# A change to a kernel

A Trainium2 kernel in raw Bass for eight cores. Each change is traced through the code before it is run; then its result is given, and at the end why.

## The inputs

The reference program's inputs, by name, type and shape, before any split over the cores:

~~~text
L0_attn_x: float32 [4, 512, 512]
L0_attn_Wqk_w: float32 [128, 512]
L0_attn_Wqk_b: float32 [128]
L0_attn_Wv_w: float32 [64, 512]
L0_attn_Wv_b: float32 [64]
L0_attn_Wo_w: float32 [512, 64]
L0_attn_Wo_b: float32 [512]
L0_ffn_base_W: float32 [512, 512]
L0_ffn_base_b: float32 [512]
L0_ffn_router_W: float32 [15, 512]
L0_ffn_router_b: float32 [15]
L0_ffn_A: float32 [8, 16, 512]
L0_ffn_B: float32 [8, 512, 16]
L0_ffn_expert_map: int32 [15]
L0_c: float32 [4, 512]
L0_wmod: float32 [512, 3072]
L1_attn_wq: float32 [512, 512]
L1_attn_wk: float32 [512, 128]
L1_attn_wv: float32 [512, 128]
L1_attn_wo: float32 [512, 512]
L1_ffn_W: float32 [512, 512]
L1_ffn_b: float32 [512]
L1_ffn_Wq: float32 [256, 512]
L1_ffn_Wk: float32 [256, 512]
L1_ffn_A: float32 [8, 16, 512]
L1_ffn_Bm: float32 [8, 512, 16]
L1_c: float32 [4, 512]
L1_wmod: float32 [512, 3072]
~~~

## The kernel

This version passes the check below. Parts that the changes do not touch are left out, as marked.

~~~python
import concourse.bass as bass
from concourse import mybir
from contextlib import ExitStack
F32 = mybir.dt.float32
F32R = mybir.dt.float32r
BF16 = mybir.dt.bfloat16
I32 = mybir.dt.int32
ALU = mybir.AluOpType
ACT = mybir.ActivationFunctionType
AX = mybir.AxisListType
CORES = 8
P = 128
D = 512
N = 512
TT = N // P
CH = D // P
OWN = P // 2
NQ = TT * OWN
UT = NQ // P
# ... lines 20 to 23 left out
NMAP = 15
E, R, DK = 8, 16, 32
# ... lines 26 to 32 stand in the diff
STEPS = 4
BLK = 32
STACK = 3 * BLK
JW = 4
HALF = P // 2
# ... lines 38 to 47 stand in the diff
UNIT1 = [(k, kt, pr, n_pr) for kt, pr, n_pr in KM1 for k in range(2)]
NU = len(UNIT1)
# ... lines 50 to 64 stand in the diff
        at[u] = free.pop(0)
        used.append((u, h // HEADS, kt))
        if h % HEADS == HEADS - 1:
            done = [n for n, g, k in used if g == h // HEADS and k == kt]
            used = [e for e in used if e[0] not in done]
            free += [at[n] for n in done]
    return at
SLOT0 = slots0()
def waits0():
    holder, waits = {}, {}
    for u, (h, kt) in enumerate(ORDER0):
        if SLOT0[u] in holder:
            g, k = ORDER0[holder[SLOT0[u]]]
            waits[u] = TT * (g // HEADS) + k
# ... lines 79 to 89 stand in the diff
NORM1 = {16: 0, 28: 1, 40: 2}
RAW1 = {14: 0, 26: 1, 38: 2}
BACK1 = 32
# ... lines 93 to 99 stand in the diff
        n, r = jobs.get(bank, 0), reads_done.get(bank, 0)
        table[job] = (bank, n, r, r + reads)
        jobs[bank], reads_done[bank] = n + 1, r + reads
    add("mod0.0", "A"), add("mod0.1", "T")
    for c, bank in enumerate(("X0", "X1", "X2", "K0")):
        add(f"t0.{c}", bank)
    add("qk0", "K1", 2), add("v0", "K2", 2)
    add("sq0.0", "T"), add("sk0.0", "K1"), add("sk0.1", "K0"), add("sq0.1", "K2")
# ... lines 108 to 117 stand in the diff
    for j, bank in enumerate(("X0", "K1")):
        add(f"ob0.{j}", bank)
    add("mod1.0", "T"), add("mod1.1", "T")
    for q, bank in enumerate(("X1", "X2", "K2", "A")):
        add(f"y0.{q}", bank)
    for c, bank in enumerate(("X0", "K0", "K1", "X1")):
        add(f"t1.{c}", bank)
    add("ar0.0", "X2", 2), add("ar0.1", "K2", 2)
    for q, bank in enumerate(("A", "K1", "K0", "X0")):
        add(f"y1.{q}", bank)
    add("w1", "X1")
    for c, bank in enumerate(("X2", "K2", "X1", "A")):
# ... lines 130 to 146 left out
        bank = ("A", "X2")[quad % 2]
# ... lines 148 to 151 left out
    for u, bank in enumerate(("X0", "X1")):
        add(f"nt1.3.{u}", bank, 2)
    for u, bank in enumerate(("A", "K2")):
        add(f"ob1.1.{u}", bank)
    add("y2.0", "K0"), add("y2.1", "K1")
    add("t3.0", "K2", 2), add("t3.1", "A", 2)
    add("ar1", "X2"), add("s0", "T", 2), add("s1", "X0", 2)
# ... lines 159 to 165 stand in the diff
GATES = (2, 5)
MOD_JOBS = [f"gate{layer}.{GATES.index(kind)}" if kind in GATES else f"mod{layer}.{kind}"
            for layer in range(2) for kind in MOD_ORDER[layer]]
BANKS = ["X0", "X1", "X2", "K0", "K1", "K2", "T", "A"]
def build(nc, t):
    with ExitStack() as ctx:
# ... lines 172 to 176 left out
        xq = sb("xq", [P, UT, D])
        hT = sb("hT", [P, CH, N])
        hTR = sb("hTR", [P, CH, N], F32R)
        hTL = sb("hTL", [P, CH, N], F32R)
        QS = sb("QS", [P, STEPS, REP // 2, TT, 2 * OWN], F32R)
        KS = sb("KS", [P, STEPS, N], F32R)
        PR = sb("PR", [P, 2, PRW])
        strips = sb("strips", [P, TT, KV, STRIP])
# ... lines 185 to 187 left out
        wmod = sb("wmod", [P, RING, CH, D])
        wsum = sb("wsum", [P, 2, D])
        wqk0 = sb("wqk0", [P, CH, P])
        wv0 = sb("wv0", [P, CH, H0 * HD0])
        wo0 = sb("wo0", [H0 * HD0 + 1, D])
# ... lines 193 to 196 left out
        wv1 = sb("wv1", [P, CH, P])
        wq1 = sb("wq1", [P, CH, D])
        wo1 = sb("wo1", [P, CH, D])
# ... lines 200 to 202 left out
        bv = sb("bv", [P, H0 * HD0])
# ... lines 204 to 212 left out
        ident = sb("ident", [P, P])
        identr = sb("identr", [P, P], F32R)
# ... lines 215 to 217 left out
        zeros = sb("zeros", [P, CH])
# ... lines 219 to 227 left out
        silu = sb("silu", [P, 2 * CH])
        modc = sb("modc", [P, 2, 6, CH])
        gsign = sb("gsign", [P, D], BF16)
        gate = sb("gate", [P, 2, D])
# ... lines 232 to 237 left out
        mcol = sb("mcol", [P, 2, 2, 8])
        mpad = sb("mpad", [P, 2, TT, P], F32R)
# ... lines 240 to 251 left out
        QS0 = QS[:, :, :, :, :].rearrange("p g r t n -> p (g r t n)")[:, 0:2 * N].rearrange("p (s n) -> p s n", s=2)
        KS0 = KS[:, 0:2, :]
        part_hi, part_lo = hTR[:, 3, :], hTL[:, 3, :]
# ... lines 255 to 260 left out
        raw0, raw1 = [w[:, :, :].rearrange("p c n -> p (c n)") for w in (wqk0, wv1)]
        oT0 = oT1[0:H0 * HD0 + 1, 0:2, :].rearrange("p a n -> p (a n)")
        hw = oT1[:, 0:2, :].rearrange("p a (t n) -> p (a t) n", t=2)
        hwT = oT1[:, 2:4, :].rearrange("p a (t n) -> p (a t) n", t=2)
        ps = {k: ctx.enter_context(nc.psum_tensor(k, [P, 512], F32)) for k in BANKS}
# ... lines 266 to 272 stand in the diff
        s_init = sem("init")
        s_const = sem("const")
        s_part, s_rows, s_silub = sem("ones_part"), sem("ones_rows"), sem("silu_spread")
        s_silu_e, s_silu = sem("silu_e"), sem("silu")
        s_fours, s_gstep, s_gate = sem("fours_set"), sem("gate_step"), sem("gate_bounded")
        s_wog, s_wg, s_bg = sem("wo_gated"), sem("w_gated"), sem("bias_gated")
# ... lines 279 to 284 left out
        s_mhi, s_mlo = sem("max_high"), sem("max_low")
        s_pv = sem("values_done")
        s_hhi, s_hlo = sem("h_high"), sem("h_low")
# ... lines 288 to 294 stand in the diff
            else:
                eng.wait_ge(s_pv, 2 * TT - 1 + p // TT * (TT - 1) + p % TT + 1 if layer else p + 1)
        def bank(job):
            return ps[JOBS[job][0]]
        def free(eng, job):
            b, _, r, _ = JOBS[job]
            if r:
                eng.wait_ge(read[b], r)
        def filled(eng, job):
            b, n, _, _ = JOBS[job]
            eng.wait_ge(full[b], n + 1)
        def drained(eng, job, short=0):
            b, _, _, r = JOBS[job]
            eng.wait_ge(read[b], r - short)
        def fill(job):
            return full[JOBS[job][0]]
        def drain(job):
            return read[JOBS[job][0]]
# ... lines 313 to 316 left out
        XN_AT = [sum(XN_TILES[:p]) for p in range(5)]
        HT_AT = {1: 0, 3: CH}
        def column_parts(u):
# ... lines 320 to 325 stand in the diff
            def chunks(w):
                return w.rearrange("(c p) n -> p c n", p=P)
            def row_to_all(dst, v, s):
                sp.dma_start(dst, v.rearrange("(a n) -> a n", a=1).to_broadcast([P, v.shape[0]])).then_inc(s, 16)
            def load_mod(layer, i):
                n = 6 * layer + i
                kind = MOD_ORDER[layer][i]
                if n < CHUNKED:
                    for c in range(CH):
# ... lines 335 to 341 stand in the diff
                sp.dma_start(wmod[:, n % RING, :, :], chunks(t[f"wmod{layer}"])[:, :, kind * D:(kind + 1) * D])\
                    .then_inc(ld_mod[n % RING], 16)
            sp.dma_start(c_in[:, :], t["c"]).then_inc(ld["c"], 16)
            sp.dma_start(consts[:, :], t["consts"]).then_inc(ld["consts"], 16)
            for q in range(TT):
                sp.dma_start(x[:, q, :], t["x"][q * P:(q + 1) * P, :]).then_inc(ld[f"x{q}"], 16)
# ... lines 348 to 358 stand in the diff
            sp.dma_start(wB[:, :], t["wB0"]).then_inc(ld["ffn0"], 16)
            row_to_all(bias[:, :], t["bbase"], ld["ffn0"])
            row_to_all(brout[:, :], t["brout"], ld["ffn0"])
            row_to_all(emap[:, :], t["emap"], ld["maps"])
            sp.dma_start(maskq[:, :], t["maskq"]).then_inc(ld["masks"], 16)
            load_mod(0, 5)
# ... lines 365 to 378 stand in the diff
            row_to_all(bias[:, :], t["b1"], ld["bias1"])
            filled(sp, "y1.3")
            sp.dma_start(wB[:, :], t["wB1"]).then_inc(ld["b1"], 16)
            for q in range(TT):
                drained(sp, f"y1.{q}")
            for odd in range(2):
                sp.dma_start(xq[odd * OWN:(odd + 1) * OWN, :, :], x[0:OWN, odd::2, :]).then_inc(ld["xq"], 16)
            load_mod(1, 5)
            filled(sp, "q1.1")
            sp.dma_start(wQK[:, :, :], chunks(t["wQK1"])).then_inc(ld["wqk1"], 16)
            filled(sp, "k1")
            sp.dma_start(wA1[:, :, :], chunks(t["wA1"])).then_inc(ld["a1"], 16)
            for u in range(UT):
                parts = column_parts(u)
                for i, part in enumerate(parts):
                    drained(sp, f"y3.{u}", len(parts) - 1 - i)
                    sp.dma_start(t["out"][u * P:(u + 1) * P, part], xq[:, u, part]).then_inc(ld["out"], 16)
            sp.wait_ge(ld["out"], 16 * (UT + 1))
        @block.gpsimd
        def _(gp):
# ... lines 399 to 417 left out
            def deviation(p, q):
                n = LN_AT[p] + q
                gp.wait_ge(s_stats, n + 1)
                gp.tensor_tensor(vareps[:, q:q + 1], mv[:, q, 1:2], epscol[:, :], ALU.add).then_inc(s_var, 1)
                gp.wait_ge(s_var, n + 1)
                gp.tensor_tensor(rstd[:, q:q + 1], vareps[:, q:q + 1], half[:, :], ALU.pow).then_inc(s_rstd, 1)
                if q == XN_TILES[p]:
                    return
                gp.wait_ge(s_rstd, n + 1)
                gp.tensor_scalar(shifts[:, q:q + 1], mv[:, q, 0:1], rstd[:, q:q + 1], -1.0, ALU.mult, ALU.mult).then_inc(s_shift, 1)
            def gated(w, which, s):
                gp.tensor_tensor(w, w, gate[0:w.shape[0], which, :], ALU.mult).then_inc(s, 1)
            def gated_bias():
                gp.tensor_tensor(gbias[:, :], bias[:, :], gate[:, 1, :], ALU.mult).then_inc(s_bg, 1)
# ... lines 432 to 441 left out
            for a in (1, 2, PICK_HI + 2):
                gp.tensor_copy(pick1[:, :, a:a + 5:4, :], ident[:, :].rearrange("p (i k d) -> p i k d", k=2, d=HD1)).then_inc(s_folded, 1)
            for a in range(2):
                gp.tensor_tensor(folded[:, a, :], ident[:, 0:OWN], ident[:, OWN:P], ALU.add).then_inc(s_folded, 1)
            gp.wait_ge(ld["maps"], 16)
            gp.tensor_copy(emapf[:, :], emap[:, :]).then_inc(s_emap, 1)
# ... lines 448 to 467 stand in the diff
            def low_parts(p, lo, hi, src):
                for c in range(CH):
                    gp.wait_ge(s_hhi, HT_AT[p] + c + 1)
                    gp.tensor_tensor(lo[:, c, :], src[:, c, :], hi[:, c, :].bitcast(F32), ALU.subtract).then_inc(s_hlo, 1)
            low_parts(1, hTL, hTR, hT)
# ... lines 473 to 479 left out
            gp.wait_ge(ld["wqk1"], 16)
# ... lines 481 to 483 left out
            gp.wait_ge(s_gate, 3)
            gp.wait_ge(ld["wo1"], 16 * 4)
# ... lines 486 to 518 left out
        def _(act):
            def modulation(layer, kind):
                job = f"mod{layer}.{kind}"
                filled(act, job)
                act.activation(modc[:, layer, kind, :], bank(job)[:, 0:CH], ACT.Identity, bias=ones[:, 0:1] if kind % 3 else 0.0)\
                    .then_inc(drain(job), 1)
            def modulated(p, c):
                shift, scale = modulated_scale(p // 2, p)
                scale_made(act, p)
                filled(act, f"t{p}.{c}")
                act.activation(hT[:, c, :], bank(f"t{p}.{c}")[:, :], ACT.Identity,
                               scale=scale[:, c:c + 1], bias=shift[:, c:c + 1]).then_inc(drain(f"t{p}.{c}"), 1)
# ... lines 531 to 543 left out
            def copy(dst, job, src):
                act.activation(dst, src, ACT.Copy).then_inc(drain(job), 1)
            def key_stack(layer, job, dst):
                filled(act, job)
                act.activation(dst, bank(job)[:, :], ACT.Identity, bias=ones_rows[:, layer:layer + 1]).then_inc(drain(job), 1)
            act.wait_ge(ld["c"], 16)
            act.activation(c_e[:, :], c_in[:, :], ACT.Exp, scale=-1.0).then_inc(s_silu_e, 1)
            normalised(0, x)
            modulation(0, 0)
            modulation(0, 1)
            for c in (0, 2):
                modulated(0, c)
            filled(act, "qk0")
            act.activation(part_hi, bank("qk0")[:, :], ACT.Identity, bias=bqk).then_inc(drain("qk0"), 1)
# ... lines 558 to 579 stand in the diff
                copy(raw0[:, half], "pv0", bank("pv0")[:, half])
            modulation(0, 3)
            for j in range(2):
                half = slice(j * N // 2, (j + 1) * N // 2)
# ... lines 584 to 590 left out
            act.activation(lg[:, :, 0:NMAP], lg[:, :, 0:NMAP], ACT.Exp).then_inc(s_ex, 1)
# ... lines 592 to 638 left out
            for u in range(UNITS1):
                k, kt, pr, n_pr = UNIT1[u % NU]
# ... lines 641 to 673 left out
        def _(dve):
# ... lines 675 to 687 left out
            def norm(p, tokens, jobs):
                for q in range(LN_TILES[p]):
                    src = tokens[:, q, :]
                    if q in BY_PE.get(p, ()):
                        filled(dve, jobs[q])
                        src = bank(jobs[q])[:, :]
                    elif jobs:
                        if p == 2:
                            dve.wait_ge(s_xb, q + 1)
                        residual(tokens[:, q, :], jobs[q])
                        drained(dve, jobs[q])
                    else:
                        dve.wait_ge(ld[f"x{q}"], 16)
                    statistics(p, q, src)
                if q < XN_TILES[p]:
                    return
                dve.wait_ge(s_rstd, LN_AT[p] + q + 1)
                dve.tensor_scalar(xn[:, q, :], tokens[:, q, :], mv[:, q, 0:1], rstd[:, q:q + 1], ALU.subtract, ALU.mult)\
                    .then_inc(s_xn_last, 1)
            def modulated(p, c, src, dst, job):
                shift, scale = modulated_scale(p // 2, p)
                scale_made(dve, p)
                filled(dve, job)
                dve.tensor_scalar(dst, src, scale[:, c:c + 1], shift[:, c:c + 1], ALU.mult, ALU.add).then_inc(drain(job), 1)
            def maxima_split(n, high, low, m, before):
                if before:
                    filled(dve, before)
                dve.tensor_tensor(high, m, m, ALU.max).then_inc(s_mhi, 1)
                dve.wait_ge(s_mhi, n + 1)
                dve.tensor_tensor(low, m, high.bitcast(F32), ALU.subtract).then_inc(s_mlo, 1)
            def mod_part(layer, kind, c):
                n = 6 * layer + MOD_ORDER[layer].index(kind)
                if n < CHUNKED:
                    dve.wait_ge(ld_first[n][c], 16)
                elif c == 0:
# ... lines 723 to 729 stand in the diff
                    dve.tensor_scalar(wsum[:, turn % 2, :], w, f, None, ALU.mult).then_inc(s_mstep, 1)
                else:
                    dve.wait_ge(s_mstep, (turn - 1) * (CH - 1) + c)
                    dve.scalar_tensor_tensor(out=wsum[:, turn % 2, :], in0=w, scalar=f, in1=wsum[:, turn % 2, :], op0=ALU.mult,
                                             op1=ALU.add).then_inc(s_mstep if c < CH - 1 else s_msum, 1)
# ... lines 735 to 742 stand in the diff
                    dve.wait_ge((s_wog, s_bg)[which], 1)
                if n:
                    dve.wait_ge(s_gate, n)
                dve.tensor_scalar(gsign[:, :], bank(job)[:, :], 0.0, 0.5, ALU.is_ge, ALU.subtract).then_inc(s_gstep, 1)
                dve.wait_ge(s_gstep, n + 1)
                dve.tensor_tensor(g, bank(job)[:, :], gsign[:, :], ALU.mult).then_inc(drain(job), 1)
                drained(dve, job)
                dve.scalar_tensor_tensor(out=g, in0=g, scalar=2 * GATE_MIN, in1=gsign[:, :], op0=ALU.max, op1=ALU.mult)\
                    .then_inc(s_gate, 1)
            dve.wait_ge(s_silu_e, 1)
            dve.tensor_scalar(c_e[:, :], c_e[:, :], 1.0, None, ALU.add).then_inc(s_silu, 1)
            dve.wait_ge(s_silu, 1)
            dve.reciprocal(c_e[:, :], c_e[:, :]).then_inc(s_silu, 1)
            dve.wait_ge(s_silu, 2)
            dve.tensor_tensor(silu[:, :], c_in[:, :], c_e[:, :], ALU.mult).then_inc(s_silu, 1)
            dve.memset(fours[:, :], 4.0).then_inc(s_fours, 1)
            dve.memset(oT0[H0 * HD0:H0 * HD0 + 1, :], 1.0).then_inc(s_const, 1)
            def spread(layer):
# ... lines 761 to 772 stand in the diff
                rows = ident[:, :].rearrange("p (j n) -> p j n", j=heads)[:, :, at:at + 2]
# ... lines 774 to 780 stand in the diff
            filled(dve, "qk0")
            drained(dve, "qk0", 1)
            dve.scalar_tensor_tensor(out=part_lo, in0=bank("qk0")[:, :], scalar=bqk, in1=part_hi.bitcast(F32),
# ... lines 784 to 795 stand in the diff
                filled(dve, job)
                dve.tensor_reduce(mcol[:, h // 2 % 2, h % 2, qt:qt + 1], bank(job)[:, :], AX.X, ALU.max, negate=True)\
                    .then_inc(drain(job), 1)
                if n == TT:
                    filled(dve, "v0")
                    dve.wait_ge(ld["bv"], 16)
                    dve.wait_ge(s_init, 9)
                    for part in range(2):
                        heads = slice(HEADS * part, HEADS * (part + 1))
                        dve.tensor_tensor(strips[:, :, heads, part * HD0:(part + 1) * HD0],
# ... lines 806 to 821 stand in the diff
            dve.tensor_tensor(onehot[:, :, :], emapf[:, None, :].to_broadcast([P, E, NMAP]),
                              eids[:, :, None].to_broadcast([P, E, NMAP]), ALU.is_equal).then_inc(s_onehot, 1)
            dve.wait_ge(s_onehot, 1)
            dve.tensor_tensor(onehot[:, :, :], onehot[:, :, :], onehot[:, :, :], ALU.add).then_inc(s_onehot, 1)
            def sums_inverted(job, rec, sums_at, reads):
                filled(dve, job)
                dve.reciprocal(rec, sums_at).then_inc(drain(job), 1)
                drained(dve, job, reads)
            for j in range(2):
# ... lines 831 to 834 left out
                for i in range(2):
                    b = slice(HEADS * i, HEADS * (i + 1))
                    dve.tensor_tensor(on[:, 2 * j, i * HALF:(i + 1) * HALF].rearrange("p (s j d) -> p s j d", s=2, d=HD0),
                                      src[:, b, 0:SUMS].rearrange("p j (s d) -> p s j d", s=2),
                                      rec[:, b, :].rearrange("p j s -> p s j")[:, :, :, None].to_broadcast([P, 2, HEADS, HD0]), ALU.mult)\
                        .then_inc(drain(job), 1)
# ... lines 841 to 896 left out
            def normalised1(quad, job, first, blocks):
                if quad == 2:
                    filled(dve, "ob1.0")
                turn = (quad + first // 2) % 2
# ... lines 901 to 904 left out
                dve.tensor_tensor(dst, src[:, :, :, 0:HD1], rec[:, :, :, None].to_broadcast([P, 2 * blocks, 2, HD1]), ALU.mult)\
                    .then_inc(drain(job), 1)
            nq = len(QM1)
            dve.wait_ge(s_init, 23)
            for n in range(STEPS * nq):
# ... lines 910 to 913 left out
                for tq in ts:
                    w = (tq + 1) * P
                    at = pr * TT + tq
                    dve.tensor_reduce(mcol[:, g % 2, k, at:at + 1], bank(job)[:, o:o + w], AX.X, ALU.max, negate=True)\
                        .then_inc(drain(job), 1)
                    o += w
                if n == 13:
                    low_part("q1.1", qp_lo[:, 2:4, :], qp_hi[:, 2:4, :])
                if n % (nq // 2) == nq // 2 - 1:
# ... lines 923 to 936 stand in the diff
            for j in range(UT):
                normalised1(3, f"nt1.3.{j}", j * TT // UT, TT // UT)
            dve.wait_ge(ld["xq"], 32)
            norm(3, xq, [f"y2.{u}" for u in range(UT)])
# ... lines 941 to 943 left out
            for c in range(CH):
                drained(dve, f"t3.{c % 2}")
                dve.tensor_copy(h3R[:, c, :], hT[:, c, 0:NQ]).then_inc(s_hhi, 1)
            for u in range(UT):
                drained(dve, f"s{u}", 1)
                dve.tensor_tensor(qk[:, u, :], bank(f"s{u}")[:, E * DK:2 * E * DK], qs[:, u, :], ALU.mult)\
                    .then_inc(drain(f"s{u}"), 1)
# ... lines 951 to 960 left out
            dve.tensor_tensor(hw[:, 0:UT, :].rearrange("p t (e r) -> p (t e) r", e=E),
                              bank("ar1")[:, 0:UT * E * R].rearrange("p (u r) -> p u r", r=R),
                              wexp[:, 0:UT, :].rearrange("p t e -> p (t e)")[:, :, None].to_broadcast([P, UT * E, R]),
                              ALU.mult).then_inc(drain("ar1"), 1)
            for u in range(UT):
                dve.wait_ge(s_xb, TT + u + 1)
                filled(dve, f"y3.{u}")
                for part in column_parts(u):
                    dve.tensor_tensor(xq[:, u, part], xq[:, u, part], bank(f"y3.{u}")[:, part], ALU.add).then_inc(drain(f"y3.{u}"), 1)
        @block.tensor
        def _(pe):
# ... lines 972 to 1002 stand in the diff
                if c == 0:
                    pe.wait_ge(s_silub, CH * (layer + 1))
                    pe.wait_ge(ld_mod[n % RING], 16 * ((n - CHUNKED) // RING + 1))
                    free(pe, job)
# ... lines 1007 to 1013 stand in the diff
                else:
                    pe.wait_ge(s_xn_last, p)
            def keep_clock(job, products):
                free(pe, job)
                for _ in range(products):
                    pe.matmul(bank(job)[:, 0:P], ident[:, :], ident[:, :], start=True, stop=True)
            def turned(p):
                for q in range(TT):
                    keep_clock(IDLE[p][0], IDLE[p][1][q])
                    tile_normalised(p, q)
                    for c in range(CH):
                        job = f"t{p}.{c}"
                        if q == 0:
                            free(pe, job)
# ... lines 1028 to 1035 stand in the diff
                return [pick1[:, i, a:a + 8, :].rearrange("p a d -> p (a d)") for a in at]
            def stack_high(cols, picks, hi, start=True):
# ... lines 1038 to 1040 left out
            def stack(cols, picks, hi, lo, start=True, stop=True):
                stack_high(cols, picks, hi, start)
                return stack_low(cols, picks, lo, stop)
            def query_stack0(g):
                job = f"sq0.{g}"
                free(pe, job)
                stack(bank(job)[:, :], picks0(0, g), part_hi, part_lo).then_inc(fill(job), 1)
            def key_stack(layer, g):
                job = f"sk{layer}.{g}"
                free(pe, job)
                stack(bank(job)[:, :], picks1(g, K_HI, K_LO) if layer else picks0(1, g), part_hi, part_lo).then_inc(fill(job), 1)
            def query_rows1(job, g, i, alone):
                free(pe, job)
                drained(pe, f"q1.{g // 2}")
                for r in (2 * i, 2 * i + 1):
                    mm = stack(bank(job)[:, (r % 2) * NQ:(r % 2 + 1) * NQ], picks1(r, Q_HI, Q_LO), qp_hi[:, g, :], qp_lo[:, g, :],
                               start=alone or r == 2 * i, stop=alone)
                return mm
            def query_stack1(g, i):
# ... lines 1060 to 1066 stand in the diff
                    drained(pe, f"sq0.{g}")
# ... lines 1068 to 1087 stand in the diff
            def values0(g, kt):
                first, last = g == 0 and kt == 0, g == 1 and kt == TT - 1
                if first:
                    drained(pe, "v0")
                    pe.wait_ge(s_init, 11)
                    free(pe, "pv0")
# ... lines 1094 to 1110 stand in the diff
                mm = pe.matmul(bank("qk0")[:, :], wqk0[:, c, :], hT[:, c, :], start=(c == 0), stop=(c == CH - 1))
            mm.then_inc(fill("qk0"), 1)
# ... lines 1113 to 1118 stand in the diff
                                   start=(c == 0), stop=(c == CH - 1))
# ... lines 1120 to 1160 stand in the diff
                for q in range(2):
                    mm = pe.transpose(bank(f"nt0.{j}")[:, q * P:(q + 1) * P], raw0[:, (2 * j + q) * P:(2 * j + q + 1) * P], ident[:, :])
                mm.then_inc(fill(f"nt0.{j}"), 1)
            modulation(0, 4)
            for j in range(2):
# ... lines 1166 to 1170 left out
                mm.then_inc(fill(f"ob0.{j}"), 1)
            pe.wait_ge(s_wog, 1)
            for q in range(TT):
# ... lines 1174 to 1178 left out
                pe.matmul(bank(job)[:, :], oT0[:, q * P:(q + 1) * P], wo0[:, :], start=q not in BY_PE[1], stop=True)\
                    .then_inc(fill(job), 1)
# ... lines 1181 to 1265 left out
            def query_major1(n):
                g, (k, pr, ts) = n // nq, QM1[n % nq]
                job = f"x1.{n}"
                rows, masked = slice(k * HALF, k * HALF + MAX1), slice(k * HALF, (k + 1) * HALF)
# ... lines 1270 to 1276 left out
                for tq in ts:
                    w = (tq + 1) * P
                    pe.matmul(bank(job)[:, o:o + w], QS[rows, g, pr, tq, :], KS[rows, g, 0:w], start=True, stop=False)
                    mm = pe.matmul(bank(job)[:, o + tq * P:o + w], folded[masked, :, :].rearrange("p a n -> p (a n)"), maskb[masked, :],
                                   start=False, stop=True)
                    o += w
                mm.then_inc(fill(job), 1)
# ... lines 1284 to 1290 stand in the diff
                mm.then_inc(fill(job), 1)
            def key_major1(u):
                g, i = u // NU, u % NU
                k, kt, pr, n_pr = UNIT1[i]
                rows = slice(k * HALF, (k + 1) * HALF)
# ... lines 1296 to 1301 left out
                pe.matmul(dst[:, :, 0, :].rearrange("p r (a n) -> p r a n", a=2), maskb[rows, :],
                          folded[rows, None, :, :].to_broadcast([HALF, n_pr, 2, OWN]), start=False, stop=True).then_inc(fill(job), 1)
# ... lines 1304 to 1425 left out
def kernel(**inputs):
# ... lines 1427 to 1460 left out
    for core in range(CORES):
        b, side = core // 2, core % 2
# ... lines 1463 to 1479 left out
    return np.stack(samples, axis=0)
~~~

## The check

Each version is built for the chip and then run in the instruction-level simulator with its race detector on. The run must end, and the outputs must be finite and agree with the reference within bounds. A version can fail by a data race, a semaphore race, a deadlock, NaN or inf, wrong values, a read of memory that it has not written, or a refusal by the build. The simulator fills memory that was never written with NaN and refuses most reads of bytes that still belong to an earlier tile. The race detector takes semaphore waits and drains, with what follows from them, as order. Queue order serves between TensorE's matmuls and transposes, except in the row-tile case below; on another engine it does not order a compute instruction's write after an earlier compute instruction's read, whatever the distance. It also counts as data races, when nothing orders them, two engines on one PSUM bank and 32-partition quadrant, reads included; two matmuls from different row tiles of one tiling mode into one bank and quadrant; and two Pool instructions in which different Q7 cores both read or both write the same 16 partitions, the cores being counted from each operand's start partition. A wait on an engine's compute instruction covers its earlier compute instructions. Most reads of SBUF or PSUM bytes last written under another tensor's name are refused, padding included.

## Change 1, to the kernel above

~~~diff
--- before.py
+++ after.py
@@ -26,7 +26,6 @@
 LORA_SCALE0 = 2.0
 RING = 4
 CHUNKED = 2
-DIRECT = (0,)
 WIDE = (2, 3, 8, 9)
 H0, HD0 = 8, 8
 KV, REP, HD1 = 8, 4, 16
@@ -38,10 +37,11 @@
 STRIP = 32
 SUMS = 16
 SLOTS = 10
+SLOTS0 = 18
 K_HI, Q_HI, Q_LO, K_LO = 0, 1, 9, 11
 PICK_HI, PICK_LO = 9, 10
 HEADS = 4
-MAX0, MAX1 = 3 * HD0, 3 * HD1
+MAX0, MAX1 = 0, 3 * HD1
 KW = [NQ - OWN * kt for kt in range(TT)]
 PRW = REP * sum(KW)
 KM1 = [(0, 0, 1), (1, 0, 1), (0, 1, 1), (1, 1, 1), (2, 0, 2), (3, 0, 2)]
@@ -50,15 +50,11 @@
 UNITS1 = STEPS * NU
 QM1 = [(k, pr, ts) for pr in range(2) for ts in ((3,), (2, 0), (1,)) for k in range(2)]
 UNITS0 = H0 * TT
-ORDER0 = [(4 * g + j, kt) for g in range(2) for j in range(2) for kt in range(TT)]
-ORDER0 = [(4 * g + h, kt) for g in range(2) for part in ([(j, kt) for j in range(2) for kt in range(TT)],
-                                                        [(2 + j, kt) for kt in range(TT) for j in range(2)]) for h, kt in part]
-MX0 = [(0, 0, 1), (0, 1, 1), (0, 2, 2), (1, 0, 2), (1, 2, 2)]
-MX0_BEFORE = {2: 1, 7: 2, 14: 3, 22: 4}
-MX0_FROM = {0: 0, 4: 1, 8: 2, 16: 3, 24: 4}
+ORDER0 = [(h, kt) for h in range(H0) for kt in range(TT)]
+LEAD0 = 6
 LAG = 2
 def slots0():
-    free, at, used, ready = list(range(SLOTS)), {}, [], []
+    free, at, used, ready = list(range(SLOTS0)), {}, [], []
     for u, (h, kt) in enumerate(ORDER0):
         if not free:
             free, ready = ready, []
@@ -79,11 +75,10 @@
         holder[SLOT0[u]] = u
     return waits
 WAIT0 = waits0()
-PV_AT0 = {ORDER0.index((4 * g + 3, kt)): (g, kt) for g in range(2) for kt in range(TT)}
+PV_AT0 = {14: (0, 0), 16: (0, 1), 18: (0, 2), 20: (0, 3), 29: (1, 0), 30: (1, 1), 31: (1, 2), 32: (1, 3)}
 PV_AT1 = {5: 0, 7: 1, 9: 2, 11: 3}
-GATE0_LEAD = {1: 0, 3: 1, 4: 2, 5: 3}
-GATE0_UNITS = {19: 0, 20: 1, 21: 2, 22: 3}
-GATE0_DVE = 10
+GATE0_UNITS = {26: 0, 27: 1, 28: 2, 29: 3}
+GATE0_DVE = 3
 GATE1_LEAD = {2: 0, 4: 1, 6: 2, 7: 3}
 GATE1_UNITS = {33: 0, 34: 1, 35: 2, 36: 3}
 GATE1_DVE = 18
@@ -93,7 +88,7 @@
 BETWEEN1 = [(0, "q", 2), (1, "q", 3), (2, "mx", 0, 1), (4, "sk", 1, 2), (5, "sq", 2, 0), (6, "sq", 2, 1),
             (9, "mx", 1, 0), (10, "sk", 1, 3), (11, "sq", 3, 0), (12, "sq", 3, 1), (14, "mx", 1, 1), (21, "mx", 2, 0), (26, "mx", 2, 1),
             (33, "mx", 3, 0), (38, "mx", 3, 1), (43, "mod", 1, 3), (47, "mod", 1, 4)]
-MOD_ORDER = [[0, 1, 2, 5, 3, 4], [0, 1, 2, 5, 3, 4]]
+MOD_ORDER = [[0, 1, 5, 2, 3, 4], [0, 1, 2, 5, 3, 4]]
 def job_table():
     table, jobs, reads_done = {}, {}, {}
     def add(job, bank, reads=1):
@@ -108,10 +103,10 @@
     for n in range(STEPS * 2 * TT):
         add(f"x0.{n}", f"X{n % 3}")
         add(f"e0.{n}", f"K{n % 3}")
-    add("gate0.0", "A")
-    for i in range(len(MX0)):
-        add(f"mx0.{i}", "T")
-    add("gate0.1", "X2")
+    add("gate0.1", "A")
+    for h in range(H0):
+        add(f"mx0.{h}", "T")
+    add("gate0.0", "X2")
     add("pv0", "A", 2), add("mod0.3", "T"), add("mod0.4", "T")
     for j, bank in enumerate(("K2", "K0")):
         add(f"nt0.{j}", bank, 3)
@@ -159,7 +154,7 @@
     add("y3.0", "X1"), add("y3.1", "K0", 2), add("w3", "K1")
     return table
 def ahead0(unit):
-    return min(UNITS0, 10 + unit + (unit >= 7))
+    return min(UNITS0, LEAD0 + 1 + unit)
 def ahead1(unit):
     return min(STEPS * len(QM1), 10 + unit + unit // 4)
 JOBS = job_table()
@@ -266,7 +261,7 @@
         full = {k: sem(f"full_{k}") for k in BANKS}
         read = {k: sem(f"read_{k}") for k in BANKS}
         ld = {k: sem(f"ld_{k}") for k in ("c", "x0", "x1", "x2", "x3", "consts", "qkv0", "wo0", "ffn0", "wbase",
-                                          "kvq1", "wo1", "w1", "wqk1", "a1", "b1", "bias1", "xq", "out", "bv", "maps", "masks")}
+                                          "kvq1", "wo1", "w1", "wqk1", "a1", "b1", "bias1", "xq", "out", "bv", "wv0", "maps", "masks")}
         ld_mod = [sem(f"ld_mod{n}") for n in range(RING)]
         ld_first = [[sem(f"ld_first{n}_{c}") for c in range(CH)] for n in range(CHUNKED)]
         s_mstep, s_msum = sem("mod_step"), sem("mod_summed")
@@ -288,7 +283,7 @@
         s_step, s_lg, s_ex, s_qs = sem("router_step"), sem("logits"), sem("expert_exp"), sem("expert_q")
         s_hw = sem("expert_weighted")
         def sums(n):
-            return sum(m not in DIRECT + WIDE for m in range(n + 1))
+            return sum(m not in WIDE for m in range(n + 1))
         def values_done(eng, layer, p):
             if p % TT == TT - 1 and (layer or p == 2 * TT - 1):
                 filled(eng, f"pv1.{p // TT}" if layer else "pv0")
@@ -320,6 +315,9 @@
             return [slice(0, D // 2), slice(D // 2, D)] if u == UT - 1 else [slice(0, D)]
         def slot(n):
             return PR[:, :, :].rearrange("p a n -> p (a n)")[:, n * N:(n + 1) * N]
+        def slot0(u):
+            n = SLOT0[u] - SLOTS
+            return slot(SLOT0[u]) if n < 0 else (wo1, wq1)[n // CH][:, n % CH, :]
         block = ctx.enter_context(nc.Block())
         @block.sync
         def _(sp):
@@ -335,7 +333,7 @@
                         sp.dma_start(wmod[:, n, c, :], t["wmod0"][c * P:(c + 1) * P, kind * D:(kind + 1) * D])\
                             .then_inc(ld_first[n][c], 16)
                     return
-                if n - RING in DIRECT + WIDE:
+                if n - RING in WIDE:
                     filled(sp, MOD_JOBS[n - RING])
                 elif n >= RING:
                     sp.wait_ge(s_msum, sums(n - RING))
@@ -348,11 +346,11 @@
             load_mod(0, 0)
             load_mod(0, 1)
             sp.dma_start(wqk0[:, :, :], chunks(t["wqk0"])).then_inc(ld["qkv0"], 16)
-            sp.dma_start(wv0[:, :, :], chunks(t["wv0"])).then_inc(ld["qkv0"], 16)
+            load_mod(0, 2)
+            sp.dma_start(wv0[:, :, :], chunks(t["wv0"])).then_inc(ld["wv0"], 16)
             row_to_all(bv[:, :], t["bv0"], ld["bv"])
-            load_mod(0, 2)
+            load_mod(0, 3)
             sp.dma_start(wo0[:, :], t["wo0"]).then_inc(ld["wo0"], 16)
-            load_mod(0, 3)
             sp.dma_start(wbase[:, :, :], chunks(t["wbase"])).then_inc(ld["wbase"], 16)
             load_mod(0, 4)
             sp.dma_start(war[:, :, :], chunks(t["war"])).then_inc(ld["ffn0"], 16)
@@ -365,14 +363,15 @@
             for i in range(3):
                 load_mod(1, i)
             sp.dma_start(wk1[:, :, :], chunks(t["wk1"])).then_inc(ld["kvq1"], 16)
+            sp.dma_start(wv1[:, :, :], chunks(t["wv1"])).then_inc(ld["kvq1"], 16)
+            load_mod(1, 3)
+            load_mod(1, 4)
+            filled(sp, "pv0")
             sp.dma_start(wq1[:, :, :], chunks(t["wq1"])).then_inc(ld["kvq1"], 16)
-            sp.dma_start(wv1[:, :, :], chunks(t["wv1"])).then_inc(ld["kvq1"], 16)
             wo_rows = t["wo1"].rearrange("(pr a half p) n -> pr p half a n", pr=2, a=2, half=2)
             for pr in range(2):
                 for half in range(2):
                     sp.dma_start(wo1[pr * HALF:(pr + 1) * HALF, 2 * half:2 * half + 2, :], wo_rows[pr, :, half]).then_inc(ld["wo1"], 16)
-            load_mod(1, 3)
-            load_mod(1, 4)
             sp.wait_ge(s_wlo, CH)
             sp.dma_start(wbase[:, :, :], chunks(t["wW1"])).then_inc(ld["w1"], 16)
             sp.wait_ge(s_bg, 1)
@@ -448,20 +447,20 @@
             gp.wait_ge(ld["masks"], 16)
             gp.tensor_copy(maskb[:, :], maskq[:, :]).then_inc(s_maskb, 1)
             gp.wait_ge(s_gate, 1)
-            gp.wait_ge(ld["wo0"], 16)
-            gated(wo0[:, :], 0, s_wog)
-            gp.wait_ge(s_gate, 2)
             gp.wait_ge(ld["wbase"], 16)
             gp.wait_ge(ld["ffn0"], 16 * 4)
             for c in range(CH):
                 gated(wbase[:, c, :], 1, s_wg)
             gp.wait_ge(s_wg, CH)
             high(wbase, w_hi, s_whi)
-            for q in range(TT):
-                deviation(1, q)
             low(wbase, w_hi, w_lo, 0, s_whi, s_wlo)
             gated(wB[:, :], 1, s_wg)
             gated_bias()
+            gp.wait_ge(s_gate, 2)
+            gp.wait_ge(ld["wo0"], 16)
+            gated(wo0[:, :], 0, s_wog)
+            for q in range(TT):
+                deviation(1, q)
             filled(gp, "pv0")
             gp.memset(strips[:, :, :, SUMS:SUMS + 1], 1.0).then_inc(s_init, 1)
             gp.memset(mpad[:, :, :, :].rearrange("p b t n -> p (b t n)").bitcast(F32), 0.0).then_inc(s_init, 1)
@@ -558,22 +557,24 @@
             act.wait_ge(s_rows, 2)
             key_stack(0, "sk0.0", KS0[:, 0, :])
             key_stack(0, "sk0.1", KS0[:, 1, :])
-            def maxima0(i):
-                g, j, n = MX0[i]
-                rows = slice(BLK * j, BLK * (j + n))
-                job = f"mx0.{i}"
+            def maxima0(h):
+                g, j = h // HEADS, h % HEADS
+                rows = slice(BLK * j, BLK * j + 2)
+                job = f"mx0.{h}"
                 filled(act, job)
                 copy(QS0[rows, g, :], job, bank(job)[rows, :])
-            maxima0(0)
-            filled(act, "sq0.1")
-            copy(QS0[:, 1, :], "sq0.1", bank("sq0.1")[:, :])
             for u in range(UNITS0):
-                if u in MX0_BEFORE:
-                    maxima0(MX0_BEFORE[u])
+                if u % TT == 0:
+                    maxima0(u // TT)
+                if u == 1:
+                    key_stack(0, "sk0.1", KS0[:, 1, :])
+                elif u == 2:
+                    filled(act, "sq0.1")
+                    copy(QS0[:, 1, :], "sq0.1", bank("sq0.1")[:, :])
                 if u in WAIT0:
                     values_done(act, 0, WAIT0[u])
                 filled(act, f"e0.{u}")
-                act.activation(slot(SLOT0[u]), bank(f"e0.{u}")[:, :], ACT.Exp).then_inc(drain(f"e0.{u}"), 1)
+                act.activation(slot0(u), bank(f"e0.{u}")[:, :], ACT.Exp).then_inc(drain(f"e0.{u}"), 1)
             filled(act, "pv0")
             for j in range(2):
                 half = slice(j * N // 2, (j + 1) * N // 2)
@@ -723,7 +724,7 @@
                     dve.wait_ge(ld_mod[n % RING], 16 * ((n - CHUNKED) // RING + 1))
                 w, f = wmod[:, n % RING, c, :], silu[:, layer * CH + c:layer * CH + c + 1]
                 turn = sums(n)
-                before = [m for m in range(n) if m not in DIRECT + WIDE and sums(m) == turn - 2]
+                before = [m for m in range(n) if m not in WIDE and sums(m) == turn - 2]
                 if c == 0:
                     if before:
                         filled(dve, MOD_JOBS[before[0]])
@@ -735,8 +736,8 @@
             def modulation(layer, kind):
                 for c in range(CH):
                     mod_part(layer, kind, c)
-            def bounded_gate(layer, which):
-                job, n = f"gate{layer}.{which}", 2 * layer + which
+            def bounded_gate(layer, which, turn):
+                job, n = f"gate{layer}.{which}", 2 * layer + turn
                 g = gate[:, which, :]
                 filled(dve, job)
                 if layer:
@@ -761,12 +762,14 @@
                 for c in range(CH):
                     dve.tensor_scalar(silub[:, c, :], fours[:, :], silu[:, layer * CH + c:layer * CH + c + 1], None, ALU.mult)\
                         .then_inc(s_silub, 1)
+            norm(0, x, None)
+            dve.wait_ge(s_silu, 3)
+            modulation(0, 0)
             dve.wait_ge(s_fours, 1)
-            dve.wait_ge(s_silu, 3)
             spread(0)
             dve.wait_ge(s_init, 7)
             dve.tensor_copy(identr[:, :], ident[:, :]).then_inc(s_const, 1)
-            for side, wide, a in ((0, 0, 0), (0, 0, 1), (0, 1, 2), (1, 0, 1), (1, 0, 2), (1, 1, 0)):
+            for side, wide, a in ((0, 0, 1), (0, 0, 2), (0, 1, 3), (1, 0, 2), (1, 0, 3), (1, 1, 1)):
                 dve.tensor_copy(pick0[:, side, :, wide, :, a, :],
                                 ident[:, side * HALF:(side + 1) * HALF].rearrange("p (g j d) -> p g j d", j=HEADS, d=HD0)).then_inc(s_const, 1)
             for layer, (heads, at) in enumerate(((HEADS, MAX0), (2, MAX1))):
@@ -774,7 +777,6 @@
                 dve.tensor_reduce(ones_part[:, layer, 0:heads], rows, AX.X, ALU.add).then_inc(s_part, 1)
                 dve.wait_ge(s_part, layer + 1)
                 dve.tensor_reduce(ones_rows[:, layer:layer + 1], ones_part[:, layer, 0:heads], AX.X, ALU.add).then_inc(s_rows, 1)
-            norm(0, x, None)
             modulation(0, 1)
             for c in (1, 3):
                 modulated(0, c, bank(f"t0.{c}")[:, :], hT[:, c, :], f"t0.{c}")
@@ -784,12 +786,9 @@
                                      op0=ALU.add, op1=ALU.subtract).then_inc(drain("qk0"), 1)
             filled(dve, "sq0.0")
             dve.tensor_copy(QS0[:, 0, :], bank("sq0.0")[:, :]).then_inc(drain("sq0.0"), 1)
-            def split0(i):
-                g, j, n = MX0[i]
-                pads = mpad[:, i % 2, :, :].rearrange("p t (j x) -> p j t x", x=BLK)[:, j:j + n]
-                first = HEADS * g + j
-                maxima_split(i, pads[:, :, :, MAX0], pads[:, :, :, MAX0 + 1], mcol[:, first // 2 % 2, first % 2:first % 2 + n, 0:TT],
-                             f"mx0.{i - 2}" if i >= 2 else None)
+            def split0(h):
+                pads = mpad[:, h % 2, :, BLK * (h % HEADS):BLK * (h % HEADS) + 2]
+                maxima_split(h, pads[:, :, 0], pads[:, :, 1], mcol[:, h // 2 % 2, h % 2, 0:TT], f"mx0.{h - 2}" if h >= 2 else None)
             for n in range(UNITS0):
                 h, qt = n // TT, n % TT
                 job = f"x0.{n}"
@@ -806,16 +805,16 @@
                                           bank("v0")[:, 0:TT * H0 * HD0].rearrange("p (t h d) -> p t h d", t=TT, h=H0)[:, :, heads],
                                           bv[:, None, :].rearrange("p a (h d) -> p a h d", h=H0)[:, :, heads].to_broadcast([P, TT, HEADS, HD0]),
                                           ALU.add).then_inc(drain("v0"), 1)
-                if qt == TT - 1 and h in (0, 1, 3, 5, 7):
+                if qt == TT - 1:
                     for last in range(n - 2, n + 1):
                         drained(dve, f"x0.{last}")
-                    split0((0, 1, 3, 5, 7).index(h))
+                    split0(h)
                 if n == GATE0_DVE:
-                    bounded_gate(0, 0)
-            bounded_gate(0, 1)
+                    bounded_gate(0, 1, 0)
+            bounded_gate(0, 0, 1)
             modulation(0, 3)
             modulation(0, 4)
-            filled(dve, "gate0.1")
+            filled(dve, "gate0.0")
             spread(1)
             dve.wait_ge(s_emap, 1)
             dve.wait_ge(s_init, 20)
@@ -923,14 +922,14 @@
                     drained(dve, f"x1.{n - 1}")
                     drained(dve, f"x1.{n}")
                     pads = mpad[:, pr, :, :].rearrange("p t (k x) -> p k t x", x=HALF)
-                    maxima_split(len(MX0) + 2 * g + pr, pads[:, :, :, MAX1], pads[:, :, :, MAX1 + 1],
+                    maxima_split(H0 + 2 * g + pr, pads[:, :, :, MAX1], pads[:, :, :, MAX1 + 1],
                                  mcol[:, g % 2, :, pr * TT:(pr + 1) * TT], f"mx1.{g - 1}.{pr}" if g else None)
                 if n == GATE1_DVE:
-                    bounded_gate(1, 0)
+                    bounded_gate(1, 0, 0)
                 if n == 40:
                     normalised1(0, "nt1.0", 0, TT)
             normalised1(1, "nt1.1", 0, TT)
-            bounded_gate(1, 1)
+            bounded_gate(1, 1, 1)
             modulation(1, 3)
             modulation(1, 4)
             normalised1(2, "nt1.2", 0, TT)
@@ -972,31 +971,11 @@
             def modulation(layer, kind):
                 job = f"mod{layer}.{kind}"
                 n = MOD_JOBS.index(job)
-                if n in DIRECT:
-                    direct(n, job)
-                    return
                 pe.wait_ge(s_msum, sums(n))
                 free(pe, job)
                 for m in range(CH):
                     mm = pe.matmul(bank(job)[:, m:m + 1], wsum[:, sums(n) % 2, m * P:(m + 1) * P], ones[:, 0:1], start=True, stop=True)
                 mm.then_inc(fill(job), 1)
-            def direct_part(n, job, c):
-                if c == 0:
-                    pe.wait_ge(s_silu, 3)
-                    free(pe, job)
-                    pe.matmul(bank(job)[:, 0:CH], ident[:, :], zeros[:, 0:CH], start=True, stop=False)
-                if n < CHUNKED:
-                    pe.wait_ge(ld_first[n][c], 16)
-                elif c == 0:
-                    pe.wait_ge(ld_mod[n % RING], 16 * ((n - CHUNKED) // RING + 1))
-                for m in range(CH):
-                    mm = pe.matmul(bank(job)[:, m:m + 1], wmod[:, n % RING, c, m * P:(m + 1) * P], silu[:, c:c + 1],
-                                   start=False, stop=(c == CH - 1 and m == CH - 1))
-                if c == CH - 1:
-                    mm.then_inc(fill(job), 1)
-            def direct(n, job):
-                for c in range(CH):
-                    direct_part(n, job, c)
             def gate_part(layer, which, c):
                 job = f"gate{layer}.{which}"
                 n = MOD_JOBS.index(job)
@@ -1007,7 +986,7 @@
                 mm = pe.matmul(bank(job)[:, :], silub[:, c, :], wmod[:, n % RING, c, :], start=(c == 0), stop=(c == CH - 1))
                 if c == CH - 1:
                     mm.then_inc(fill(job), 1)
-            IDLE = {0: ("v0", (0, 1, 1, 0)), 1: ("ar0.0", (3, 2, 2, 0)), 2: ("k1", (0, 0, 0, 3))}
+            IDLE = {0: ("v0", (0, 2, 2, 2)), 1: ("ar0.0", (3, 2, 2, 0)), 2: ("k1", (0, 0, 0, 3))}
             def tile_normalised(p, q):
                 if q < XN_TILES[p]:
                     pe.wait_ge(s_xn, XN_AT[p] + q + 1)
@@ -1028,8 +1007,6 @@
                         mm = pe.transpose(bank(job)[:, q * P:(q + 1) * P], xn[:, q, c * P:(c + 1) * P], ident[:, :])
                         if q == TT - 1:
                             mm.then_inc(fill(job), 1)
-                    if p == 0 and q < TT - 1:
-                        direct_part(0, "mod0.0", q)
             def picks0(side, g):
                 return [pick0[:, side, g, wide].rearrange("p j a d -> p (j a d)") for wide in range(2)]
             def picks1(i, *at):
@@ -1060,7 +1037,7 @@
                 query_rows1(f"sq1.{g}.{i}", g, i, True).then_inc(fill(f"sq1.{g}.{i}"), 1)
             def query_major0(n):
                 h, qt = n // TT, n % TT
-                g, rows = h // HEADS, slice(h % HEADS * BLK, h % HEADS * BLK + MAX0)
+                g, rows = h // HEADS, slice(h % HEADS * BLK, (h % HEADS + 1) * BLK)
                 job = f"x0.{n}"
                 if n % (HEADS * TT) == 0:
                     drained(pe, f"sk0.{g}")
@@ -1068,20 +1045,19 @@
                 free(pe, job)
                 pe.matmul(bank(job)[:, :], QS0[rows, g, qt * P:(qt + 1) * P], KS0[rows, g, :], start=True, stop=True)\
                     .then_inc(fill(job), 1)
-            def maxima_turned0(i):
-                job, g = f"mx0.{i}", MX0[i][0]
+            def maxima_turned0(h):
+                job = f"mx0.{h}"
+                pe.wait_ge(s_mlo, h + 1)
                 free(pe, job)
-                stack(bank(job)[:, :], picks0(0, g), part_hi, part_lo, stop=False)
-                pe.wait_ge(s_mlo, i + 1)
                 for qt in range(TT):
-                    mm = pe.matmul(bank(job)[:, qt * P:(qt + 1) * P], mpad[:, i % 2, qt, :], identr[:, :], start=False, stop=(qt == TT - 1))
+                    mm = pe.matmul(bank(job)[:, qt * P:(qt + 1) * P], mpad[:, h % 2, qt, :], identr[:, :], start=True, stop=True)
                 mm.then_inc(fill(job), 1)
             def key_major0(u):
                 h, kt = ORDER0[u]
                 g, rows = h // HEADS, slice(h % HEADS * BLK, (h % HEADS + 1) * BLK)
                 job = f"e0.{u}"
-                if u in MX0_FROM:
-                    drained(pe, f"mx0.{MX0_FROM[u]}")
+                if kt == 0:
+                    drained(pe, f"mx0.{h}")
                 free(pe, job)
                 pe.matmul(bank(job)[:, :], KS0[rows, g, kt * P:(kt + 1) * P], QS0[rows, g, :], start=True, stop=True)\
                     .then_inc(fill(job), 1)
@@ -1094,17 +1070,17 @@
                 for j in range(HEADS):
                     u = ORDER0.index((HEADS * g + j, kt))
                     drained(pe, f"e0.{u}")
-                    mm = pe.matmul(bank("pv0")[j * STRIP:(j + 1) * STRIP, :], strips[:, kt, HEADS * g + j, :], slot(SLOT0[u]),
+                    mm = pe.matmul(bank("pv0")[j * STRIP:(j + 1) * STRIP, :], strips[:, kt, HEADS * g + j, :], slot0(u),
                                    start=first, stop=last)
                 mm.then_inc(fill("pv0") if last else s_pv, 1)
             pe.wait_ge(s_init, 6)
-            keep_clock("v0", 12)
+            keep_clock("v0", 32)
             turned(0)
-            direct_part(0, "mod0.0", TT - 1)
+            modulation(0, 0)
             keep_clock("v0", 4)
             modulation(0, 1)
-            keep_clock("v0", 12)
-            pe.wait_ge(ld["qkv0"], 16 * 2)
+            keep_clock("v0", 6)
+            pe.wait_ge(ld["qkv0"], 16)
             free(pe, "qk0")
             for c in range(CH):
                 drained(pe, f"t0.{c}")
@@ -1113,6 +1089,7 @@
             def value_block0(kt):
                 w = H0 * HD0
                 if kt == 0:
+                    pe.wait_ge(ld["wv0"], 16)
                     free(pe, "v0")
                 for c in range(CH):
                     mm = pe.matmul(bank("v0")[:, kt * w:(kt + 1) * w], hT[:, c, kt * P:(kt + 1) * P], wv0[:, c, :],
@@ -1120,41 +1097,39 @@
                 if kt == TT - 1:
                     mm.then_inc(fill("v0"), 1)
             pe.wait_ge(s_const, 8)
-            value_block0(0)
             first = [("sq0.0", picks0(0, 0)), ("sk0.0", picks0(1, 0))]
+            gate_part(0, 1, 0)
             drained(pe, "qk0", 1)
             for job, picks in first:
                 free(pe, job)
                 stack_high(bank(job)[:, :], picks, part_hi)
+            gate_part(0, 1, 1)
             drained(pe, "qk0")
             for job, picks in first:
                 stack_low(bank(job)[:, :], picks, part_lo).then_inc(fill(job), 1)
-            value_block0(1)
+            gate_part(0, 1, 2)
+            value_block0(0)
             for n in range(ahead0(-1)):
                 query_major0(n)
                 if n == 0:
+                    gate_part(0, 1, 3)
+                elif n <= 3:
+                    value_block0(n)
+            for u in range(UNITS0):
+                if u % TT == 0:
+                    maxima_turned0(u // TT)
+                if u == 0:
                     key_stack(0, 1)
-                elif n in (2, 3):
-                    value_block0(n)
-                elif n == 6:
                     query_stack0(1)
-                if n in GATE0_LEAD:
-                    gate_part(0, 0, GATE0_LEAD[n])
-            maxima_turned0(0)
-            for u in range(UNITS0):
-                if u in MX0_BEFORE:
-                    maxima_turned0(MX0_BEFORE[u])
                 key_major0(u)
                 for n in range(ahead0(u - 1), ahead0(u)):
                     query_major0(n)
-                if u - LAG in PV_AT0:
-                    values0(*PV_AT0[u - LAG])
-                if u in GATE0_UNITS:
-                    gate_part(0, 1, GATE0_UNITS[u])
-            modulation(0, 3)
-            for u in range(UNITS0 - LAG, UNITS0):
                 if u in PV_AT0:
                     values0(*PV_AT0[u])
+                if u in GATE0_UNITS:
+                    gate_part(0, 0, GATE0_UNITS[u])
+            modulation(0, 3)
+            values0(*PV_AT0[UNITS0])
             for j in range(2):
                 drained(pe, "pv0", 1 - j)
                 free(pe, f"nt0.{j}")
@@ -1284,7 +1259,7 @@
             def maxima_turned1(g, pr):
                 job = f"mx1.{g}.{pr}"
                 query_rows1(job, g, pr, False)
-                pe.wait_ge(s_mlo, len(MX0) + 2 * g + pr + 1)
+                pe.wait_ge(s_mlo, H0 + 2 * g + pr + 1)
                 dst = bank(job)[:, :].rearrange("p (a t n) -> p t a n", a=2, t=TT)
                 for tq in range(TT):
                     mm = pe.matmul(dst[:, tq], mpad[:, pr, tq, :], identr[:, :].rearrange("p (a n) -> p a n", a=2), start=False, stop=(tq == TT - 1))
~~~

### Trace

1. Hunks in order.
- Constants: `DIRECT` goes, `SLOTS0 = 18`, `MAX0 = 0`.
- `ORDER0` becomes head by head, `LEAD0 = 6`, and `PV_AT0`, `GATE0_UNITS` and `GATE0_DVE` are new.
- `MOD_ORDER[0]` puts kind 5 before 2.
- Job table: `gate0.1` on A, eight `mx0.h` on T, `gate0.0` on X2.
- `ahead0` becomes `LEAD0 + 1 + unit`.
- New load semaphore `wv0`; `sums` without `DIRECT`; `slot0(u)` extends into `wo1`, `wq1`.
- SP: loads reordered, with `wq1` and `wo1` after `filled(sp, "pv0")`.
- Pool: `wo0` gating and `deviation(1, q)` move later.
- ACT: `maxima0(h)` per head, and the `sk0.1` and `sq0.1` reads placed in the unit loop.
- DVE: `modulation(0, 0)` added, `norm(0)` earlier, pick columns shifted, `split0(h)`, gate turns.
- PE: direct modulation goes, and the layer 0 issue order is rewritten.

2. SP order. Does holding `wq1` behind `filled(sp, "pv0")` block something that pv0 needs? Loads printed before it: `load_mod(1, 0)` has n = 6 and waits on `MOD_JOBS[2] = gate0.1`; `load_mod(1, 1)` waits on `gate0.0`; `load_mod(1, 2)` waits for `sums(4)`. The latest, `load_mod(1, 4)`, has n = 10 and waits for the sum of job 6, `mod1.0`. None of these needs `wq1`. Slots 10 to 17 of `slot0` are rows of `wo1` then `wq1`, 8 x [P, 512], so index `n // CH` stays in 0..1. Their loads wait for pv0's final matmul, which comes after every slot read on PE. Closed by that wait.

3. PE start. `ahead0(-1)` = 6, so x0.0 to x0.5 are issued first, with v0's four blocks around n = 0..3. DVE reduces x0.0..x0.3, then `split0(0)` has no `before`, so `s_mlo` reaches 1 and `maxima_turned0(0)` can run. At n = 4 DVE drains v0, which the bank K2 needs for `sq0.1`; x0.4 was issued in the lead. No cycle appears there.

4. Maxima rows. `maxima0(h)` writes `QS0[BLK*j : BLK*j+2, g]`, start partitions 0, 32, 64 or 96. Could PE still be reading that head's queries? Before u = 4, `ahead0(3)` = 10, so x0.4..x0.7 precede mx0.1 on PE, and ACT waits `filled(mx0.1)`. The fill covers them.

5. ACT around `sk0.1`. The context lines kept from before the loop are
`key_stack(0, "sk0.0", KS0[:, 0, :])` and `key_stack(0, "sk0.1", KS0[:, 1, :])`.
The added lines inside the loop are `if u == 1: key_stack(0, "sk0.1", KS0[:, 1, :])`. So the job is read twice, each time with `.then_inc(drain(job), 1)` on `read["K0"]`. PE fills it only once.

6. Does the first read deadlock? ACT waits there before `maxima0(0)`. PE at u = 0 does `maxima_turned0(0)`, `key_stack(0, 1)`, `query_stack0(1)`, and only then `key_major0(0)`, which waits for mx0.0 to be drained. `sk0.1` is filled without ACT's maxima, so ACT goes on. No deadlock.

7. The count on K0. The table's jobs there are t0.3 (read total 1), sk0.1 (2), e0.0 (3), e0.3 (4), e0.6 (5), e0.9 (6), e0.12 (7). Actual increments: DVE's t0.3 gives 1, ACT's first sk0.1 gives 2, exp of e0.0 gives 3, the second sk0.1 at u = 1 gives 4, e0.3 gives 5, e0.6 gives 6, e0.9 gives 7. From a count of 4 on, every K0 wait is met one read early.

8. What the second read takes: `filled(act, "sk0.1")` asks full["K0"] >= 2, long met. K0 then holds e0.0's scores, so `KS0[:, 1, :]`, the keys of heads 4 to 7, becomes scores plus the ones column. Those values are wrong. Is the read itself a race with e0.3? e0.3 asks read >= 3, which exp(e0.0) meets. But PE issues e0.2 first, on K2, whose `free` waits for `sq0.1`, drained by ACT at u = 2 after the second read. That closes the overlap, as a wait covers ACT's earlier instructions.

9. Do the early K0 waits matter for e0.6? It asks read >= 4, already met. Yet `key_major0(4)` waited for mx0.1, which ACT drains at u = 4 after exp(e0.3). Covered. e0.9 is covered likewise by mx0.2 at u = 8, and e0.12 by mx0.3 at u = 12, after exp(e0.9).

10. Now `PV_AT0[14] = (0, 0)`. `values0(0, 0)` takes j = 0..3, u = 0, 4, 8, 12, each with `drained(pe, f"e0.{u}")`. For u = 12 the wait is read["K0"] >= 7, met by exp(e0.9). The matmul then reads `slot0(12)`, which ACT's `act.activation(slot0(u), ...)` at u = 12 writes. Does another PE wait cover that exp? mx0.3 is drained just before it on ACT; e0.13 waits for e0.10, e0.14 for e0.11; the query matmuls wait on DVE, and the drains of sk0.1 and sq0.1 before x0.16 are old. None reaches exp(e0.12).

11. So a PE read of SBUF slot 12 is unordered against ACT's write. A second conflict follows at u = 15: e0.15 on K0 asks read >= 7, so PE may overwrite K0 while ACT reads e0.12. Both are missing order whatever the actual timing, which a detector working from waits sees.

12. Remaining places. `wv0` has its own load semaphore, and `value_block0(0)` waits for it. `split0(h)` waits for `mx0.{h-2}` before reusing its mpad buffer. `bounded_gate(0, 1, 0)` and `(0, 0, 1)` keep `s_gate` turns 0 and 1, and Pool's gated `wbase` waits for 1, `wo0` for 2. The full Pool waits and the initial zeroing of `pick0` are left out.

13. Ranking. The duplicated drain makes the wait for e0.12 one short, so an unordered ACT write and PE read are met at unit 14, in the first head group. The corrupted keys of heads 4 to 7 are first multiplied at x0.16, before that point on PE, and would give wrong values, but the final comparison comes later. The forecast is a data race, with wrong values as the fallback.

Verdict before the run: it fails with a data race (chance of passing: 3 in 100).

### Result

The version failed with a data race.

~~~text
PsumBankConflict: PSUM bank conflict (core 0): Activation READ(K0) and the earlier PE WRITE(K0) both use PSUM bank 3, partitions 0-31, and nothing orders them: the earlier instruction is PE instruction #161 and engine Activation is only synchronized with PE instructions through #151.
Prior Instruction I-1657 :  PE Matmult wait:S[read_K0]>=7 out=[dt.float32@K0_set:[[512, 128], [1, 512]]] in=[dt.float32r@QS_set+393216:[[4096, 32], [1, 512]], dt.float32r@KS_set+196992:[[2048, 32], [1, 128]]] start_tensor_calc=True stop_tensor_calc=True tile_size=(32, 128) tile_position=(96, 0)  update:S[full_K0]++1
Current Instruction I-409 : ACT Activation wait:S[full_K0]>=7 out=[dt.float32@wo1_set+1024:[[2048, 128], [1, 512]]] in=[dt.float32@K0_set:[[512, 128], [1, 512]], 0, 1, 0] func=ActivationFunctionType.Exp  update:S[read_K0]++1
~~~

## Trying a fix

Step 11 of the trace names this conflict and steps 5 and 7 its source: the matmul with `read_K0>=7` is e0.15's, the activation with `full_K0>=7` is e0.12's exp. The read of sk0.1 inside the loop must go: e0.0 needs the earlier one.

~~~diff
--- before.py
+++ after.py
@@ -567,7 +567,5 @@
                 if u % TT == 0:
                     maxima0(u // TT)
-                if u == 1:
-                    key_stack(0, "sk0.1", KS0[:, 1, :])
-                elif u == 2:
+                if u == 2:
                     filled(act, "sq0.1")
                     copy(QS0[:, 1, :], "sq0.1", bank("sq0.1")[:, :])
~~~

With one read of sk0.1, read_K0 reaches 7 only after the exp of e0.12, so e0.15 and values0(0, 0) are both ordered, and the keys of heads 4 to 7 stay intact. ACT still reads sk0.1 before e0.0 needs K0, and sq0.1 before e0.2 needs K2, so no cycle arises. What remains is a second fault in the reordered Pool work or in left-out lines; the printed counts agree, so passing is more likely than not. Chance of passing: 77 in 100.

The patched version passed the check.

The run confirms the patch: it passes, so the waits on K0 are exact again and the check found no second fault behind them; the patched version was not run on a chip. The patch cures the fault and gives up only the in-loop place of the `sk0.1` read. Deleting the read before the loop instead would deadlock: e0.0 needs K0 drained of sk0.1, while ACT at u = 0 waits for e0.0.

## Why change 1 failed

On its own, a wait on a bank's read count orders a fill after the previous read only if each job drains exactly as often as `job_table` says. `add("sk0.1", "K0")` takes the default `reads=1`. Before the change only the call ahead of the unit loop drained it, and that single read kept every later K0 wait exact.

A chip is harmed (not run): the second read replaces head 4 to 7 keys with e0.0's scores, and the Trainium skill's PSUM page says that colliding readers mostly get wrong data.

The trace in hindsight. Step 7 decided it, with the K0 count one read ahead; step 11 names the exact pair reported. Step 13 forecast the data race rightly and put the pair of unit 14 first; the message names the bank pair of unit 15. The slot 12 pair of step 10 follows from the same short wait and was not reported. The overwritten keys of step 8 are certain in the code, but no run reached the comparison with them. The patched version has neither fault, since its single ACT read of sk0.1 is before the loop. Step 12 left the Pool parts open as left out; the failing run did not settle them, and the patched version passed with them unchanged.

To carry over. When a bank's read is moved to a new place, search the whole engine program for a copy left at the old place, and recount the drain increments against the job table's reads, since one surplus increment lets later waits on that bank pass a read early, which is a race wherever no other wait covers that read.
